# A change to a kernel

A Trainium2 kernel in raw Bass. Each change is traced through the code before it is run; then its result is given, and at the end why.

## The inputs

From the reference program:

~~~python
kernel_name = 'mk_adaln_ffn_d4_seqx_r8_fb1cd3'
~~~

The reference program's inputs, by name, type and shape:

~~~text
x: float32 [4, 256, 256]
fside_BxSxS_0: float32 [4, 256, 256]
cond_512: float32 [4, 64]
L0_cond_w: float32 [256]
L0_cond_u: float32 [256]
L0_ffn_w_gate: float32 [1024, 256]
L0_ffn_w_up: float32 [1024, 256]
L0_ffn_w_down: float32 [256, 1024]
L1_cond_w: float32 [256]
L1_cond_u: float32 [256]
L1_ffn_rw1: float32 [256, 128]
L1_ffn_rw2: float32 [128, 8]
L1_ffn_w1: float32 [8, 256, 1024]
L1_ffn_b1: float32 [8, 1024]
L1_ffn_w2: float32 [8, 1024, 256]
L1_ffn_b2: float32 [8, 256]
L2_cond_w: float32 [256]
L2_cond_u: float32 [256]
L2_ffn_wq_gate: int32 [704, 256]
L2_ffn_s_gate: float32 [704]
L2_ffn_wq_up: int32 [704, 256]
L2_ffn_s_up: float32 [704]
L2_ffn_wq_down: int32 [256, 704]
L2_ffn_s_down: float32 [256]
L3_cond_w: float32 [256]
L3_cond_u: float32 [256]
L3_ffn_ln_w: float32 [256]
L3_ffn_ln_b: float32 [256]
L3_ffn_W1: float32 [1024, 256]
L3_ffn_b1: float32 [1024]
L3_ffn_W2: float32 [256, 1024]
L3_ffn_b2: float32 [256]
~~~

## The kernel

This version passes the check below. Parts that the changes do not touch are left out, as marked.

~~~python
from contextlib import ExitStack
import concourse.bass as bass
from concourse import mybir
P = 128
ALU = mybir.AluOpType
ACT = mybir.ActivationFunctionType
F32 = mybir.dt.float32
F32R = mybir.dt.float32r
BF16 = mybir.dt.bfloat16
I32 = mybir.dt.int32
I16 = mybir.dt.int16
# ... lines 12 to 17 stand in the diff
    T = NT // P
    KC = C // P
    L = 4
    H0 = 1024
    HC0 = H0 // P
    E = A["moe_w1"].shape[0]
# ... lines 24 to 30 left out
    RING = 3
    TILES = 2 * NT // P + E - 1
    with ExitStack() as ctx:
        def sb(name, shape, dt=F32):
            return ctx.enter_context(nc.sbuf_tensor(name, shape, dt))
        def sem(name):
            return ctx.enter_context(nc.semaphore(name))
        x = sb("x", [P, T, C])
        with nc.sbuf_tensor("y2r", [P, 2, 2, KC, 256], F32R) as y2r:
            pass
# ... lines 41 to 48 stand in the diff
        nf, nb, df, db, gv = (scr[:, i * NT:(i + 1) * NT] for i in range(5))
        decay = scr[:, 5 * NT:6 * NT + 1]
        template = scr[:, 6 * NT + 8:7 * NT + 9]
        ratio = sb("ratio", [P, 2, KC, NT])
        yT = sb("yT", [P, KC, NT])
# ... lines 54 to 57 left out
        cond = sb("cond", [P, B, A["cond"].shape[1]])
        tf = sb("tf", [P, 4, B])
        identf = sb("identf", [P, P])
# ... lines 61 to 67 stand in the diff
        wd = big[:, 4096:6144].rearrange("p (c n) -> p c n", c=HC0)
        wgu_t = big[:, 6144:8192].bitcast(BF16).rearrange("p (m k h) -> p m k h", m=2, k=KC)
        wd_t = big[:, 8192:9216].bitcast(BF16).rearrange("p (c n) -> p c n", c=HC0)
# ... lines 71 to 74 left out
        y0t = ratio[:, 0].rearrange("p k t -> p (k t)").rearrange("p (t c) -> p t c", t=T)
        rt1 = ratio[:, 1].rearrange("p k t -> p (k t)").rearrange("p (t c) -> p t c", t=T)
        dc = [w3T[:, k].bitcast(F32) for k in range(2)]
        r0 = [big[:, 13312:14336], big[:, 14336:15360], yT[:, 0], yT[:, 0]]
        swept = [(df, db, nf, nb), (yT[:, 0], yT[:, 1], big[:, 11264:12288], big[:, 12288:13312])]
        swept += [swept[0], swept[0]]
        gv0 = [gv, big[:, 15360:16384], gv, gv]
        decay0 = [decay, big[:, 9216:9216 + NT + 1], decay, decay]
        silu0 = big[:, 15360:16384].rearrange("p (b n) -> p b n", b=2)
        W2_AT = KC * HI
        EW = W2_AT + IC * C
# ... lines 86 to 109 left out
        gl3 = [big[:, 8704 + 512 * j:9216 + 512 * j].bitcast(BF16) for j in range(2)]
        m3 = big[:, 9728:10752]
        q3 = [big[:, 10752 + 512 * j:11264 + 512 * j].bitcast(BF16) for j in range(2)]
# ... lines 113 to 119 stand in the diff
        amax = small[:, 8:16]
        r_ = small[:, 16:24]
        ax = small[:, 24:32]
        kq = small[:, 32:40]
        fx = small[:, 40:56].rearrange("p (m t) -> p m t", m=2)
        wsum = small[:, 56:59]
        wmean = small[:, 59:62]
        wscale = small[:, 62:65]
        rw1 = sb("rw1", [P, KC, P])
        rw2 = sb("rw2", [P, E])
# ... lines 130 to 136 stand in the diff
        zeros = sb("zeros", [P, C])
        tri = sb("tri", [P, P])
        Y1 = nc.dram_tensor("token_rows", (1 + NT, C), F32, kind="Internal").ap()
        YT = nc.dram_tensor("choice_rows", (1 + 2 * NT + E, C), F32, kind="Internal").ap()
# ... lines 141 to 188 left out
        NAMES = """zeroed ld_sgu ld_v ld_small ld_w ld_w3 ld_cb y1_ready y1_tr cum_ready
            table_ready rowo_ready xt_ready xt_copy h1_ready ld_b2
            yo_ready ld_v1 ld_wgu ld_wd ld_x ld_router ld_l2 ld_l3rows consts iota_done
            act_step dve_step pool_step tf_sum tf_ready tf2_ready decay_ready sx_ready ek_raw ek_ready ekv_ready clamped euk_ready
            ratio_ready gv0_ready swept den_ps num_ps dc_ready n3_taken r0_ready num_used wabs wabs_sum wscale_ready w_ternary y0_ready
            stat_sq stat_max stat_tok pow_ready scale_ready q_magic q_tr qT_ready gu_ready
            silu_ready z_ready sq2 amax2 rms2_in rms2_pow scale2 q2_magic q2_tr q2T_ready
            down_ready q2T_last x_l0 sig1 yT_ready rh_ready rh_gelu logits lg_shift lg_exp last_gelu last_sum last_ps last_row  masks_ready             gate_ready gcT_tr gcT_ready ps1_ready ps2_ready bias_ready l1_done             w3q w3t w3_copy l2_int xt2_tr sig2 y2_ready y2h_ready y2T_ready gu2_ready silu2_ready h2_ready down2 x_l2             r3_tr r3_copy sig3 y3_ready var3 pow3 hq3 hq3_tr hq3T u3_ready a3_ready g3_ready q3_ready
            q3_tr q3T_ready d3_ready ob_ready x_done stored w3_copy2 r3_copy2 bias_added br_ready b1_ready ld_b1 b1_turned b1s_ready w1_ready y1_stored a_ready b_ready rows_ps rows_ready ek_free zero_row""".split()
        s = {n: sem(n) for n in NAMES}
# ... lines 199 to 204 stand in the diff
        for p in range(G):
            turns += [(p, c, m) for c in range(HP2) for m in range(2)]
            if p == 0:
                turns += ["x1", "x2"]
            elif p == 1:
# ... lines 210 to 223 left out
        def tile_cols(i):
            return slice(i * P, (i + 1) * P)
# ... lines 226 to 231 left out
        def transpose_w3(pe, te):
            pe.wait_ge(s["w3q"], 2)
            for b in range(4):
                bank = ps[b][:].bitcast(BF16)
                for j in range(8):
                    if b < 2:
                        src = w3q[:, 0, j * C + b * P:j * C + (b + 1) * P]
                    else:
                        c, k = 4 * (b - 2) + j // 2, j % 2
                        src = w3q[:, 1, k * H3:(k + 1) * H3].rearrange("p (i r) -> p r i", r=HC3)[:, c]
# ... lines 242 to 244 left out
        def _(sp):
            sp.dma_start(cond[:], A["cond"].unsqueeze(0).to_broadcast([P, B, A["cond"].shape[1]])).then_inc(s["ld_small"], 16)
# ... lines 247 to 259 left out
            sp.dma_start(Y1[0:1, :], zeros[0:1, :]).then_inc(s["zero_row"], 16)
            sp.wait_ge(s["x_l0"], T)
            sp.dma_start(b1r, A["moe_b1"]).then_inc(s["ld_b1"], 16)
            for e in range(E):
# ... lines 264 to 270 left out
                at = (e % RING) * EW
# ... lines 272 to 280 left out
            sp.dma_start(cb[0:E - 1, :], YT[1 + 2 * NT:2 * NT + E, :]).then_inc(s["ld_cb"], 16)
            sp.wait_ge(s["ratio_ready"], 4)
            sp.wait_ge(s["ps1_ready"], 2 * TILES)
            for p in range(1, G):
                for k in range(2):
                    at = 1 + k * NT + 2 * p * P
                    sp.dma_start(yr[k][:, 2 * p:2 * p + 2], YT[at:at + 2 * P, :].rearrange("(t p) c -> p t c", p=P)).then_inc(ld_yr[p], 16)
# ... lines 288 to 293 left out
        def _(pool):
            gp = nc.gpsimd
            steps = [0]
            def link(ins):
                steps[0] += 1
                ins.then_inc(s["pool_step"], 1)
                pool.wait_ge(s["pool_step"], steps[0])
            gp.memset(zeros[:], 0.0).then_inc(s["zeroed"], 1)
            gp.memset(tri[:], 1.0)
# ... lines 303 to 312 stand in the diff
            link(gp.iota(cand[:, 0, :].bitcast(I32), pattern=[[1, E]], base=0, channel_multiplier=0))
            gp.tensor_copy(iota_e, cand[:, 0, :].bitcast(I32))
            link(gp.iota(crow_i[:].bitcast(I32), pattern=[[0, 1]], base=0, channel_multiplier=1))
            gp.tensor_copy(iota_p[:, 0:1], crow_i[:].bitcast(I32))
            link(gp.iota(rowi[:, 0:1].bitcast(I32), pattern=[[0, 1]], base=1, channel_multiplier=1))
            gp.tensor_copy(iota_p[:, 1:2], rowi[:, 0:1].bitcast(I32))
            link(gp.iota(xg[:, 0, 0:P].bitcast(I32), pattern=[[1, P]], base=0, channel_multiplier=0))
            gp.tensor_copy(iota_r[:], xg[:, 0, 0:P].bitcast(I32))
            link(gp.iota(xg[:, 1, 0:2 * T].bitcast(I32), pattern=[[1, 2 * T]], base=0, channel_multiplier=0))
            gp.tensor_copy(iota_i[:], xg[:, 1, 0:2 * T].bitcast(I32).rearrange("p (k t) -> p k t", k=2))
            link(gp.iota(table[:, 0:TILES], pattern=[[1, TILES]], base=0, channel_multiplier=0))
            gp.tensor_copy(iota_t[:], table[:, 0:TILES])
            gp.affine_select(out=tri[:], in_=tri[:], compare_op=ALU.is_gt, fill=0.0, base=0,
                             pattern=[[1, P]], channel_multiplier=-1)
            gp.memset(reset.rearrange("p (e t) -> p e t", t=T)[:, :, 0:1], 0.0)
# ... lines 328 to 335 stand in the diff
                gp.tensor_tensor(dst, src, pexp[:, 0:dst.shape[1]], ALU.pow).then_inc(dst_sem, 1)
            power(0, s["stat_tok"], 1, r_, ss, s["pow_ready"])
            for q in range(T // 2):
                power(q, s["rms2_in"], q + 1, r_[:, 2 * q:2 * q + 2], ss[:, 2 * q:2 * q + 2], s["rms2_pow"])
            for b in range(T // 2):
                pool.wait_ge(s["y1_ready"], b + 1)
                gp.dma_start(Y1[1 + 2 * b * P:1 + (2 * b + 2) * P, :].rearrange("(t p) c -> p t c", p=P),
# ... lines 343 to 346 left out
            def bias_term(n):
# ... lines 348 to 353 left out
                elif n == 4:
                    gp.tensor_copy(br[96:P], brf[96:P]).then_inc(s["br_ready"], 1)
# ... lines 356 to 358 left out
                else:
                    part = slice(64, P) if n == 1 else slice(96, P)
                    link(gp.tensor_tensor(brf[part], brf[part], br[part], ALU.subtract))
            for j in range(TILES + 5):
# ... lines 363 to 378 left out
                if j >= 5:
                    pool.wait_ge(s["yo_ready"], j - 4)
                    gp.indirect_dma_start(out=YT, out_offset=bass.IndirectOffsetOnAxis(ap=rowo[:, j - 5:j - 4], axis=0),
                                          in_=yo[:, (j - 5) % 2], in_offset=None).then_inc(yg_stored[(j - 5) % 2], 16)
            for p in range(G):
                power(p, s["var3"], p + 1, r_[:, 2 * p:2 * p + 2], ss[:, 2 * p:2 * p + 2], s["pow3"])
        @block.scalar
        def _(act):
            sc = nc.scalar
            steps = [0]
            def link(ins):
# ... lines 390 to 395 stand in the diff
            act.wait_ge(s["tf_sum"], 1)
            sc.activation(tf[:, 1], tf[:, 0], ACT.Exp).then_inc(s["tf_ready"], 1)
            def exp_k(k):
                act.wait_ge(s["ek_raw"], k + 1)
                sc.activation(ek[:, k], ek[:, k], ACT.Exp).then_inc(s["ek_ready"], 1)
            def euk(n):
                act.wait_ge(s["clamped"], n + 1)
                sc.activation(g[:, (n // KC) % 2, n % KC], g[:, (n // KC) % 2, n % KC], ACT.Exp).then_inc(s["euk_ready"], 1)
            def decay_of(n):
                if n >= 2:
# ... lines 406 to 417 stand in the diff
                link(sc.activation(src, src, ACT.Identity, bias=magic[:, 0:1], scale=wscale[:, m:m + 1]))
                sc.activation(dst, src, ACT.Sign, bias=magic[:, 1:2]).then_inc(s["w_ternary"], 1)
            exp_k(0)
            act.wait_ge(s["tf2_ready"], 1)
            act.wait_ge(s["consts"], 1)
            for b in range(B):
                ins = sc.activation(decay[:, b * S + 1:(b + 1) * S], tf[:, 2, b:b + 1].to_broadcast([P, S - 1]), ACT.Copy,
                                    scale=ew[:, 0, 0:1])
# ... lines 426 to 431 stand in the diff
            decay_of(1)
            euk(1)
            act.wait_ge(s["ld_wgu"], 32)
            act.wait_ge(s["ld_wd"], 16)
            for m in range(3):
                src = wgu[:, m] if m < 2 else wd
# ... lines 438 to 468 stand in the diff
                    act.wait_ge(s["gu_ready"], n + 1)
                    if n >= 2:
                        act.wait_ge(s["z_ready"], n - 1)
                    sc.activation(silu0[:, n % 2], ps[6 - 2 * (n % 2)][:], ACT.Silu,
                                  scale=fx[:, 0, i:i + 1]).then_inc(s["silu_ready"], 1)
# ... lines 474 to 478 left out
            def offset(i):
                act.wait_ge(s["scale2"], i // 2 + 1)
                sc.activation(z[:, i % 4], z[:, i % 4], ACT.Identity, bias=magic[:, 0:1],
                              scale=kq[:, i:i + 1]).then_inc(s["q2_magic"], 1)
            def evict(i):
                for h in range(2):
# ... lines 485 to 487 left out
                    sc.activation(q2T[i % 2][:, 4 * h:4 * h + 4], ps[h][:].rearrange("p (c t) -> p c t", c=4),
                                  ACT.Identity, bias=magic[:, 1:2]).then_inc(s["q2T_ready"], 1)
            for p in range(T // 2):
                a, b = 2 * p, 2 * p + 1
                silu(a)
# ... lines 493 to 498 stand in the diff
                if p >= 1:
                    evict(a - 2)
                square(b)
                if p == T // 2 - 1:
                    sc.preload_act_table_set("natural_log_exp_and_others")
                if p >= 1:
# ... lines 505 to 511 stand in the diff
            sc.preload_act_table(ACT.Sigmoid)
            for i in range(T):
                act.wait_ge(s["x_l0"], i + 1)
                sc.activation(y1[:, i], x[:, i], ACT.Sigmoid).then_inc(s["sig1"], 1)
            for h in range(2):
                for k in range(KC):
                    act.wait_ge(s["y1_tr"], 2 * h + k + 1)
                    sc.activation(yT[:, k, h * 512:(h + 1) * 512], ps[4 + 2 * h + k][:], ACT.Copy).then_inc(s["yT_ready"], 1)
# ... lines 520 to 523 left out
            sc.activation(pr, lg, ACT.Exp).then_inc(s["lg_exp"], 1)
            for n in range(4, 2 * L):
                euk(n)
            def copy_gcT(h):
                act.wait_ge(s["gcT_tr"], h + 1)
                sc.activation(gcT[:, h * 512:(h + 1) * 512], ps[6][0:2 * E, :], ACT.Copy).then_inc(s["gcT_ready"], 1)
            def copy_w1(j):
                at = act.value_load(table[0:1, j:j + 1], min_val=0, max_val=(RING - 1) * EW)
# ... lines 532 to 537 left out
                sc.activation(w1c[j % 3], big[:, bass.ds(at, W2_AT)], ACT.Copy).then_inc(s["w1_ready"], 1)
# ... lines 539 to 541 left out
            sc.activation(b1s, ps[5][:, 0:IC * (TILES + 1)].rearrange("p (c j) -> p c j", c=IC), ACT.Copy).then_inc(s["b1s_ready"], 1)
            def copy_xT(j):
# ... lines 544 to 546 left out
                sc.activation(ygT[:, j % 2].rearrange("p k t -> p (k t)"), ps[0][:, 0:C], ACT.Copy).then_inc(s["xt_copy"], 1)
            def gelu_tile(j):
                if j >= 2:
                    act.wait_ge(s["ps2_ready"], j - 1)
                for c in range(IC):
                    if c % 4 == 0:
                        act.wait_ge(s["ps1_ready"], 2 * j + c // 4 + 1)
                    ins = sc.activation(hT[j % 2][:, c], ps[1 + 2 * (j % 2) + c // 4][:, (c % 4) * P:(c % 4 + 1) * P], ACT.Gelu,
                                        bias=b1s[:, c, j:j + 1])
                    if c % 4 == 3:
                        ins.then_inc(s["h1_ready"], 1)
            def store_yo(j):
# ... lines 559 to 561 left out
                sc.activation(yo[:, j % 2], ps[5 + 2 * (j % 2)][:, 0:C], ACT.Copy).then_inc(s["yo_ready"], 1)
# ... lines 563 to 600 left out
            sc.activation(last_w2[0:E, :], ps[6][0:E, 0:C], ACT.Copy).then_inc(s["last_row"], 1)
            store_yo(TILES - 1)
            for b in range(2, 4):
                act.wait_ge(s["w3t"], b + 1)
                sc.activation(w3T[:, 1, (b - 2) * 1024:(b - 1) * 1024], ps[b][:].bitcast(BF16), ACT.Copy).then_inc(s["w3_copy2"], 1)
            for b in range(2, 4):
                act.wait_ge(s["r3_tr"], b + 1)
                sc.activation(r3t[:, 2 * b:2 * b + 2].rearrange("p t c -> p (t c)"), ps[4 + b][:], ACT.Copy).then_inc(s["r3_copy2"], 1)
# ... lines 609 to 611 left out
            for k in range(2):
                act.dma_start(yr[k][:, 0:2], YT[1 + k * NT:1 + k * NT + 2 * P, :].rearrange("(t p) c -> p t c", p=P)).then_inc(ld_yr[0], 16)
            def sigmoid_l2(p):
                act.wait_ge(s["xt2_tr"], p + 1)
                sc.activation(yT[:, :, 256 * p:256 * (p + 1)], bank_of(f"x{p}")[:].rearrange("p (k t) -> p k t", k=KC),
                              ACT.Sigmoid).then_inc(s["sig2"], 1)
            def head_y2(p):
# ... lines 619 to 621 left out
                sc.activation(y2r[:, p % 2, 0], yT[:, :, 256 * p:256 * (p + 1)], ACT.Copy).then_inc(s["y2h_ready"], 1)
            def sigmoid_l3(p):
# ... lines 624 to 626 left out
                sc.activation(y3[p % 2], x[:, 2 * p:2 * p + 2].rearrange("p t c -> p (t c)"), ACT.Sigmoid).then_inc(s["sig3"], 1)
            def silu_l2(p, c):
# ... lines 629 to 632 left out
                for j in range(2):
                    ins = sc.activation(silu2[n % 3][:, 256 * j:256 * j + 256], bank_of((p, c, 0))[:, 256 * j:256 * j + 256], ACT.Silu,
                                        scale=sgu[:, 0, 2 * c + j:2 * c + j + 1])
                ins.then_inc(s["silu2_ready"], 1)
            def copy_hqT(p):
                act.wait_ge(s["hq3_tr"], p + 1)
                sc.activation(hqT[p % 2], ps[6][:].bitcast(BF16)[:, 0:512].rearrange("p (k t) -> p k t", k=KC),
                              ACT.Copy).then_inc(s["hq3T"], 1)
            def copy_u3(i):
                for h in range(2):
# ... lines 643 to 645 left out
                    sc.activation(a3[i % 2][:, h * 512:(h + 1) * 512], ps[4 + h][:], ACT.Copy).then_inc(s["a3_ready"], 1)
# ... lines 647 to 651 left out
            def copy_q3T(i):
# ... lines 653 to 655 left out
                sc.activation(q3T[i % 2], turn_bank[i][:].bitcast(BF16).rearrange("p (c t) -> p c t", c=HC3),
                              ACT.Copy).then_inc(s["q3T_ready"], 1)
            def copy_last(h):
                act.wait_ge(s["q3_tr"], T + h)
                act.wait_ge(s["d3_ready"], T - 2)
                sc.activation(q3T[(T - 1) % 2][:, 4 * h:4 * h + 4], last_bank[h][:].bitcast(BF16)[:, 0:4 * P].rearrange("p (c t) -> p c t", c=4),
                              ACT.Copy).then_inc(s["q3T_ready"], 1)
            def copy_ob(i):
# ... lines 664 to 666 left out
                sc.activation(ob[:, i % 4], ps[7][:, 0:C], ACT.Copy).then_inc(s["ob_ready"], 1)
# ... lines 668 to 732 left out
        def _(dve):
            ve = nc.vector
            steps = [0]
            def link(ins):
                steps[0] += 1
                ins.then_inc(s["dve_step"], 1)
                dve.wait_ge(s["dve_step"], steps[0])
            def clamp(n):
                l, k = n // KC, n % KC
                ve.tensor_scalar(g[:, l % 2, k], v[:, k], wu[:, 1, l, k:k + 1], 30.0, ALU.add, ALU.min).then_inc(s["clamped"], 1)
            dve.wait_ge(s["ld_small"], 32)
            link(ve.tensor_reduce(tf[:, 0], cond[:], AX.X, ALU.add))
            ve.tensor_scalar(tf[:, 0], tf[:, 0], -1.0, 80.0, ALU.mult, ALU.min).then_inc(s["tf_sum"], 1)
            dve.wait_ge(s["ld_v"], 16)
            ve.tensor_scalar(ek[:, 0], v[:, 0], 30.0, None, ALU.min).then_inc(s["ek_raw"], 1)
# ... lines 748 to 750 left out
            ve.tensor_scalar(tf[:, 2], tf[:, 1], 0.5, 0.5, ALU.mult, ALU.add).then_inc(s["tf2_ready"], 1)
            clamp(0)
            dve.wait_ge(s["ld_v1"], 16)
            ve.tensor_scalar(ek[:, 1], v[:, 1], 30.0, None, ALU.min).then_inc(s["ek_raw"], 1)
            clamp(1)
            ve.tensor_scalar(tf[:, 0], tf[:, 1], -0.2, -0.8, ALU.mult, ALU.add).then_inc(s["tf2_ready"], 1)
            ve.tensor_scalar(tf[:, 3], tf[:, 1], 0.2, 0.8, ALU.mult, ALU.add)
            def sweep(n, of_den, back=None):
                k = n % KC
                dve.wait_ge(s["decay_ready"], n + 1)
                if of_den:
                    dve.wait_ge(s["ek_ready"], k + 1)
                    if n >= 2:
                        dve.wait_ge(s["den_ps"], n - 1 if n == 2 else 3)
                else:
                    dve.wait_ge(s["ekv_ready"], k + 1)
                    if n >= 2:
                        dve.wait_ge(s["num_ps"], n - 1 if n == 2 else 3)
                src = (ek if of_den else ekv)[:, k]
                fwd, bwd = swept[n][0:2] if of_den else swept[n][2:4]
# ... lines 771 to 778 stand in the diff
            def make_gv(n):
                dve.wait_ge(s["euk_ready"], n + 1)
# ... lines 781 to 797 stand in the diff
                for h in range(2):
                    c = slice(h * 512, (h + 1) * 512)
# ... lines 800 to 822 stand in the diff
                link(ve.tensor_tensor(df, df, db[:], ALU.add))
                link(ve.tensor_tensor(num, num, nb[:], ALU.add))
                link(ve.tensor_tensor(df, df, gk, ALU.add))
# ... lines 826 to 829 left out
                link(ve.reciprocal(df, df))
                for b in range(B):
                    c = slice(b * S, (b + 1) * S)
                    ins = ve.scalar_tensor_tensor(num[:, c], df[:, c], tf[:, 3, b:b + 1], num[:, c], ALU.mult, ALU.mult)
                ins.then_inc(s["ratio_ready"], 1)
                dve.wait_ge(s["ratio_ready"], n - 3)
            sweep(0, True)
            make_ekv(0)
            make_gv(0)
# ... lines 839 to 883 stand in the diff
                                 ps[4 + (q + 2) % 4][:].rearrange("p (k t) -> p k t", k=KC), MAGIC, None,
                                 ALU.subtract).then_inc(s["qT_ready"], 1)
            def gate_z(i):
                for h in range(2):
# ... lines 888 to 891 left out
                    ve.scalar_tensor_tensor(z[:, i % 4, h * 512:(h + 1) * 512], ps[7 - 2 * (n % 2)][:],
                                            fx[:, 1, i:i + 1], silu0[:, n % 2], ALU.mult, ALU.mult).then_inc(s["z_ready"], 1)
            def amax_z(i):
                dve.wait_ge(s["z_ready"], 2 * i + 2)
                ve.tensor_reduce(amax[:, i:i + 1], z[:, i % 4], AX.X, ALU.max,
                                 apply_absolute_value=True).then_inc(s["amax2"], 1)
            def floor_n3(h):
                dve.wait_ge(s["den_ps"], 4 + h)
# ... lines 900 to 922 stand in the diff
                if p == 1:
                    sweep(2, False, back=True)
                elif p == 2:
                    sweep(3, True, back=False)
                elif p == 3:
                    floor_n3(0)
                    sweep(3, False, back=False)
# ... lines 930 to 940 stand in the diff
                    floor_n3(1)
# ... lines 942 to 959 stand in the diff
            add_down(dve, ve, T - 1)
            for b in range(T // 2):
                dve.wait_ge(s["sig1"], 2 * b + 2)
                if b == 0:
                    dve.wait_ge(s["n3_taken"], 3)
                elif b == 2:
                    rt1_n3(1)
                    dve.wait_ge(s["n3_taken"], 4)
                yb = y1[:, 2 * b:2 * b + 2]
                ve.tensor_tensor(yb, yb, rt1[:, 2 * b:2 * b + 2], ALU.mult).then_inc(s["y1_ready"], 1)
# ... lines 970 to 979 left out
            ve.tensor_tensor(lg, l_ps, rmax.unsqueeze(2).to_broadcast([P, T, E]), ALU.subtract).then_inc(s["lg_shift"], 1)
# ... lines 981 to 1067 left out
            for m in range(2):
# ... lines 1069 to 1074 left out
                ve.tensor_tensor(w3q[:, m].rearrange("p (n j) -> p n j", j=32), w3v, half, ALU.subtract).then_inc(s["w3q"], 1)
# ... lines 1076 to 1086 left out
            for c in range(IC):
                at = (E - 1) % RING * EW + W2_AT + c * C
# ... lines 1089 to 1119 left out
            def rest_y2(p):
# ... lines 1121 to 1124 left out
                ve.tensor_tensor(y2r[:, p % 2, 1], yT[:, :, c], y2r[:, p % 2, 0].bitcast(F32), ALU.subtract).then_inc(s["y2T_ready"], 1)
# ... lines 1126 to 1199 left out
            low, high = slice(0, HC3 // 2), slice(HC3 // 2, HC3)
# ... lines 1201 to 1222 left out
                mark(("unit", i), ve.tensor_scalar(unit_of(i).bitcast(I16).rearrange("p (n q) -> p n q", q=4),
                                                   top_of(i).bitcast(I16).unsqueeze(2).to_broadcast(by_block), 7.0 * 128, 6.0 * 128,
                                                   ALU.max, ALU.subtract))
# ... lines 1226 to 1381 left out
        @block.tensor
        def _(pe):
# ... lines 1384 to 1409 stand in the diff
            add_all(4, 1, True)
# ... lines 1411 to 1421 stand in the diff
                if n >= 2:
                    pe.wait_ge(s["z_ready"], n - 1)
                for m in range(2):
                    for k in range(KC):
                        ins = te.matmul(ps[6 + m - 2 * (n % 2)][:], q0T[:, k, tile_cols(i)],
# ... lines 1427 to 1443 left out
            def down(i):
# ... lines 1445 to 1450 left out
                elif i == 0:
                    pe.wait_ge(s["w_ternary"], 3)
# ... lines 1453 to 1473 stand in the diff
                a, b = 2 * p, 2 * p + 1
                gate_up(b, 0)
# ... lines 1476 to 1482 stand in the diff
                if p < T // 2 - 1:
                    gate_up(a + 2, 0)
# ... lines 1485 to 1487 left out
                if p == 1:
                    pe.wait_ge(s["num_used"], 3)
                down(a - 2)
                down(b - 2)
                if p == 2:
# ... lines 1493 to 1509 stand in the diff
                        ins = te.transpose(ps[bank + i // 2][:, (i % 2) * C + k * P:(i % 2) * C + (k + 1) * P],
                                           ratio[:, l % 2, k, tile_cols(i)], identf[:])
# ... lines 1512 to 1532 left out
            te.matmul(ps[7][:, 0:2 * T * E], onesf[:], small[:, 320:448], start=True, stop=True).then_inc(s["cum_ready"], 1)
# ... lines 1534 to 1576 left out
            for j in range(TILES):
                at = pe.value_load(table[0:1, j:j + 1], min_val=0, max_val=(RING - 1) * EW)
# ... lines 1579 to 1596 left out
            te.matmul(ps[6][0:E, 0:C], last_e[:, 0], last_w2[:], start=True, stop=True).then_inc(s["last_ps"], 1)
# ... lines 1598 to 1610 left out
            def bias(p):
# ... lines 1612 to 1624 left out
            def gate_up_l2(p, c, m):
# ... lines 1626 to 1628 left out
                for part in range(2):
                    if c == 0 and m == 0:
                        pe.wait_ge(s["y2T_ready" if part else "y2h_ready"], p + 1)
# ... lines 1632 to 1657 left out
            def up_l3(i):
                pe.wait_ge(s["hq3T"], i // 2 + 1)
                for h in range(2):
# ... lines 1661 to 1667 left out
                    te.matmul(ps[4 + h][:], pick[:], b1t[:, h * 512:(h + 1) * 512], start=False, stop=True).then_inc(s["u3_ready"], 1)
# ... lines 1669 to 1681 left out
            def down_l3(i):
# ... lines 1683 to 1689 left out
                te.matmul(ps[7][:, 0:C], pick[:], br[:, H3:H3 + C], start=False, stop=True).then_inc(s["d3_ready"], 1)
# ... lines 1691 to 1766 left out
def kernel(**inputs):
# ... lines 1768 to 1771 left out
    B, S, C = a["x"].shape
# ... lines 1773 to 1812 left out
~~~

## The check

Each version is built for the chip and then run in the instruction-level simulator with its race detector on. The run must end, and the outputs must be finite and agree with the reference within bounds. A version can fail by a data race, a semaphore race, a deadlock, NaN or inf, wrong values, a read of memory that it has not written, or a refusal by the build. The simulator fills memory that was never written with NaN and refuses most reads of bytes that still belong to an earlier tile.

## Change 1, to the kernel above

~~~diff
--- before.py
+++ after.py
@@ -12,6 +12,8 @@
 U32 = mybir.dt.uint32
 AX = mybir.AxisListType
 MAGIC = 1.5 * 2.0 ** 23
+LN_TINY = 2.0 ** -60
+LN_FLOOR = 18.420680743952367
 def bass_adaln_ffn_stack(nc: bass.Bass, A, out: bass.AP):
     B, S, C = A["x_bsc"].shape[0], 256, 256
     NT = B * S
@@ -41,8 +43,9 @@
         v = sb("v", [P, KC, NT])
         with nc.sbuf_tensor("qgu", [P, 2, KC, HQ], F32R) as qgu:
             pass
-        ek = sb("ek", [P, KC, NT])
-        ekv = sb("ekv", [P, KC, NT])
+        ek_pad = sb("ek", [P, KC, NT + 8])
+        ekv_pad = sb("ekv", [P, KC, NT + 8])
+        ek, ekv = ek_pad[:, :, 0:NT], ekv_pad[:, :, 0:NT]
         g = sb("g", [P, 2, KC, NT])
         y1 = sb("y1", [P, T, C])
         scr = sb("scr", [P, 7360])
@@ -61,7 +64,8 @@
         identb = sb("identb", [P, P], BF16)
         pick = sb("pick", [P, P], BF16)
         onesf = sb("onesf", [P, P])
-        magic = sb("magic", [P, 2])
+        magic = sb("magic", [P, 4])
+        identt = sb("identt", [P, B, P])
         w3T = sb("w3T", [P, 2, KC * H3], BF16)
         ps = [ctx.enter_context(nc.psum_tensor(f"bank{i}", [P, 512], F32)) for i in range(8)]
         wgu = big[:, 0:4096].rearrange("p (m k h) -> p m k h", m=2, k=KC)
@@ -113,7 +117,7 @@
         q3T = [big[:, 11776 + 512 * j:12288 + 512 * j].bitcast(BF16).rearrange("p (c t) -> p c t", c=HC3) for j in range(2)]
         ob = big[:, 12800:13312].bitcast(BF16).rearrange("p (t c) -> p t c", t=4)
         b1t = big[:, 13312:13824].bitcast(BF16)
-        w3nat = [ek[:].rearrange("p k t -> p (k t)"), ekv[:].rearrange("p k t -> p (k t)")]
+        w3nat = [w[:].rearrange("p k t -> p (k t)")[:, 0:KC * NT] for w in (ek_pad, ekv_pad)]
         w3q = v[:].rearrange("p k t -> p (k t)").bitcast(BF16).rearrange("p (m n) -> p m n", m=2)
         r3t = g[:, 1].rearrange("p k t -> p (k t)").rearrange("p (t c) -> p t c", t=T)
         ss = small[:, 0:8]
@@ -130,7 +134,6 @@
         cb = sb("cb", [2 * E, C])
         xg = sb("xg", [P, 3, C])
         ygT = sb("ygT", [P, 2, KC, P])
-        nident = ygT[:, 0, 0]
         yo = sb("yo", [P, 2, C])
         squares0 = [xg[:, j // 2].bitcast(BF16)[:, (j % 2) * C:(j % 2 + 1) * C] for j in range(6)] + \
                    [yo[:, 0].bitcast(BF16)[:, j * C:(j + 1) * C] for j in range(2)]
@@ -199,6 +202,8 @@
         ld_xg = [sem(f"ld_xg_{i}") for i in range(3)]
         yg_stored = [sem(f"yg_stored_{i}") for i in range(2)]
         ld_yr = [sem(f"ld_yr_{p}") for p in range(G)]
+        s["fx_ready"] = sem("fx_ready")
+        s["identt_ready"] = sem("identt_ready")
         block = ctx.enter_context(nc.Block())
         HP2 = HC2 // 2
         turns = ["x0"]
@@ -303,10 +308,13 @@
             gp.memset(reset, 1.0)
             gp.memset(fresh, 1.0)
             gp.memset(identf[:], 0.0)
-            gp.memset(nident, 0.0)
             gp.memset(onesf[:], 1.0)
             gp.memset(magic[:, 0:1], MAGIC)
             gp.memset(magic[:, 1:2], -MAGIC)
+            gp.memset(magic[:, 2:3], LN_TINY)
+            gp.memset(magic[:, 3:4], LN_FLOOR)
+            gp.memset(ek_pad[:, :, NT:NT + 1], 0.0)
+            gp.memset(ekv_pad[:, :, NT:NT + 1], 0.0)
             gp.memset(pexp, -0.5)
             for w in (decay0[0], decay0[1], template):
                 gp.memset(w[:, 0:NT + 1:S], 0.0)
@@ -328,8 +336,6 @@
             gp.memset(fresh.rearrange("p (t e) -> p t e", e=E)[:, :, 0:1], 0.0).then_inc(s["iota_done"], 1)
             link(gp.affine_select(out=identf[:], in_=identf[:], compare_op=ALU.not_equal, fill=1.0, base=0,
                                   pattern=[[-1, P]], channel_multiplier=1))
-            gp.affine_select(out=nident, in_=nident, compare_op=ALU.not_equal, fill=-1.0, base=0,
-                             pattern=[[-1, P]], channel_multiplier=1)
             gp.tensor_copy(identb[:], identf[:]).then_inc(s["consts"], 1)
             def power(i, src_sem, n, dst, src, dst_sem):
                 pool.wait_ge(src_sem, n)
@@ -390,6 +396,7 @@
                 steps[0] += 1
                 ins.then_inc(s["act_step"], 1)
                 act.wait_ge(s["act_step"], steps[0])
+            sc.preload_act_table_set("natural_log_exp_and_others")
             act.wait_ge(s["ld_small"], 32)
             link(sc.activation(ew[:], wu[:, 0], ACT.Exp))
             link(sc.activation(ew[:], ew[:], ACT.Exp, scale=-1.0))
@@ -406,12 +413,16 @@
                     act.wait_ge(s["swept"], 4 if n == 2 else 12)
                 sc.activation(decay0[n], template, ACT.Copy, scale=ew[:, n // KC, n % KC:n % KC + 1]).then_inc(s["decay_ready"], 1)
             def invert(n):
-                if n < 3:
-                    act.wait_ge(s["dc_ready"], n + 1)
-                else:
-                    act.wait_ge(s["n3_taken"], 2)
-                link(sc.activation(r0[n], dc[n % 2], ACT.Ln))
-                sc.activation(r0[n], r0[n], ACT.Exp, scale=-1.0).then_inc(s["r0_ready"], 1)
+                act.wait_ge(s["den_ps"], n + 1)
+                for h in range(2):
+                    ins = sc.activation(r0[n][:, h * 512:(h + 1) * 512], ps[4 * (n % 2) + h][:], ACT.Ln, bias=magic[:, 2:3])
+                link(ins)
+                link(sc.activation(r0[n], r0[n], ACT.Relu, bias=magic[:, 3:4]))
+                sc.activation(r0[n], r0[n], ACT.Exp, bias=magic[:, 3:4], scale=-1.0).then_inc(s["r0_ready"], 1)
+            def invert_last():
+                act.wait_ge(s["n3_taken"], 2)
+                link(sc.activation(r0[3], dc[1], ACT.Ln))
+                sc.activation(r0[3], r0[3], ACT.Exp, scale=-1.0).then_inc(s["r0_ready"], 1)
             def ternary(m):
                 src = wgu[:, m] if m < 2 else wd
                 dst = wgu_t[:, m] if m < 2 else wd_t
@@ -426,6 +437,10 @@
             ins.then_inc(s["decay_ready"], 1)
             exp_k(1)
             euk(0)
+            act.wait_ge(s["tf2_ready"], 2)
+            for b in range(B):
+                ins = sc.activation(identt[:, b], identf[:], ACT.Copy, scale=tf[:, 0, b:b + 1])
+            ins.then_inc(s["identt_ready"], 1)
             for b in range(B):
                 ins = sc.activation(template[:, b * S + 1:(b + 1) * S], tf[:, 2, b:b + 1].to_broadcast([P, S - 1]), ACT.Copy)
             link(ins)
@@ -438,31 +453,27 @@
                 dst = wgu_t[:, m] if m < 2 else wd_t
                 ins = sc.activation(dst, src, ACT.Abs, accum_out=wsum[:, m:m + 1])
             ins.then_inc(s["wabs"], 1)
+            invert(0)
             act.wait_ge(s["ld_x"], 16)
-            link(sc.activation(y0t, x[:], ACT.Sigmoid))
-            act.wait_ge(s["tf2_ready"], 2)
-            for b in range(B):
-                yb = y0t[:, 2 * b:2 * b + 2]
-                sc.activation(yb, yb, ACT.Copy, scale=tf[:, 0, b:b + 1]).then_inc(s["sx_ready"], 1)
+            sc.activation(y0t, x[:], ACT.Sigmoid).then_inc(s["sx_ready"], 1)
             sc.preload_act_table_set("natural_log_exp_and_others")
-            invert(0)
+            invert(1)
+            euk(2)
             act.wait_ge(s["wscale_ready"], 1)
             ternary(0)
             decay_of(2)
-            invert(1)
-            euk(2)
             ternary(1)
-            euk(3)
             act.wait_ge(s["y0_ready"], KC)
             for i in range(T):
                 sc.activation(squares0[i], y0t[:, i], ACT.Square, accum_out=ss[:, i:i + 1]).then_inc(s["stat_sq"], 1)
-            ternary(2)
             act.wait_ge(s["scale_ready"], 1)
             for i in range(T):
                 sc.activation(y0t[:, i], y0t[:, i], ACT.Identity, bias=magic[:, 0:1],
                               scale=kq[:, i:i + 1]).then_inc(s["q_magic"], 1)
+            euk(3)
             invert(2)
             sc.preload_act_table(ACT.Silu)
+            act.wait_ge(s["fx_ready"], 1)
             def silu(i):
                 for h in range(2):
                     n = 2 * i + h
@@ -493,6 +504,8 @@
                 if p >= 1:
                     offset(a - 2)
                 silu(b)
+                if p == 0:
+                    ternary(2)
                 if p >= 1:
                     offset(b - 2)
                 square(a)
@@ -505,7 +518,7 @@
                     evict(b - 2)
                 if p == 1:
                     decay_of(3)
-            invert(3)
+            invert_last()
             for i in (T - 2, T - 1):
                 offset(i)
             evict(T - 2)
@@ -771,8 +784,9 @@
                 if not back:
                     ve.tensor_tensor_scan(fwd, decay0[n][:, 0:NT], src, 0.0, ALU.mult, ALU.add).then_inc(s["swept"], 1)
                 if back is not False:
-                    ve.tensor_tensor_scan(bwd[:, ::-1], decay0[n][:, NT:0:-1], src[:, ::-1], 0.0,
-                                          ALU.mult, ALU.add).then_inc(s["swept"], 1)
+                    ahead = (ek_pad if of_den else ekv_pad)[:, k, NT:0:-1]
+                    ve.tensor_tensor_scan(bwd[:, ::-1], ahead, decay0[n][:, NT:0:-1], 0.0,
+                                          ALU.add, ALU.mult).then_inc(s["swept"], 1)
             def make_ekv(k):
                 dve.wait_ge(s["ek_ready"], k + 1)
                 ve.tensor_tensor(ekv[:, k], ek[:, k], v[:, k], ALU.mult).then_inc(s["ekv_ready"], 1)
@@ -781,17 +795,21 @@
                 if n >= 2:
                     dve.wait_ge(s["num_ps"], 1 if n == 2 else 3)
                 ve.tensor_tensor(gv0[n], g[:, n // KC, n % KC], v[:, n % KC], ALU.mult).then_inc(s["gv0_ready"], 1)
-            def floor_ps(n):
-                dve.wait_ge(s["den_ps"], n + 1)
-                for h in range(2):
-                    ins = ve.tensor_scalar(dc[n % 2][:, h * 512:(h + 1) * 512], ps[4 * (n % 2) + h][:], 1e-8, None, ALU.max)
-                ins.then_inc(s["dc_ready"], 1)
-                dve.wait_ge(s["dc_ready"], n + 1)
             def newton(n):
                 dve.wait_ge(s["r0_ready"], n + 1)
                 d = dc[n % 2]
-                link(ve.tensor_tensor(d, d, r0[n], ALU.mult))
+                for h in range(2):
+                    c = slice(h * 512, (h + 1) * 512)
+                    ins = ve.scalar_tensor_tensor(d[:, c], ps[4 * (n % 2) + h][:], 1e-8, r0[n][:, c], ALU.max, ALU.mult)
+                ins.then_inc(s["dc_ready"], 1)
+            def newton_end(n):
+                dve.wait_ge(s["dc_ready"], n + 1)
+                d = dc[n % 2]
                 link(ve.scalar_tensor_tensor(d, d, 2.0, r0[n], ALU.subtract, ALU.mult))
+            def newton_last():
+                dve.wait_ge(s["r0_ready"], 4)
+                link(ve.tensor_tensor(dc[1], dc[1], r0[3], ALU.mult))
+                link(ve.scalar_tensor_tensor(dc[1], dc[1], 2.0, r0[3], ALU.subtract, ALU.mult))
             def y0_of(n):
                 d = dc[n]
                 dve.wait_ge(s["num_ps"], n + 1)
@@ -800,23 +818,22 @@
                     ins = ve.tensor_tensor(d[:, c], d[:, c], ps[4 * n + 2 + h][:], ALU.mult)
                 ins.then_inc(s["num_used"], 1)
                 dve.wait_ge(s["num_used"], n + 1)
-                dve.wait_ge(s["sx_ready"], B)
+                dve.wait_ge(s["sx_ready"], 1)
                 yk = y0t[:, :, n * P:(n + 1) * P]
                 ve.tensor_tensor(yk, yk, d.rearrange("p (t c) -> p t c", t=T), ALU.mult).then_inc(s["y0_ready"], 1)
-            def rt1_of(n, b, src):
+            def rt1_of(n, h, bank):
                 c = slice((n % KC) * P, (n % KC + 1) * P)
-                return ve.scalar_tensor_tensor(rt1[:, 2 * b:2 * b + 2, c], dc[n % 2][:, b * 256:(b + 1) * 256].rearrange("p (t c) -> p t c", t=2),
-                                               tf[:, 0, b:b + 1], src.rearrange("p (t c) -> p t c", t=2), ALU.mult, ALU.mult)
+                return ve.tensor_tensor(rt1[:, 4 * h:4 * h + 4, c], dc[n % 2][:, h * 512:(h + 1) * 512].rearrange("p (t c) -> p t c", t=4),
+                                        bank[:].rearrange("p (t c) -> p t c", t=4), ALU.mult)
             def late_ratio(n):
                 l, k = n // KC, n % KC
                 num, gk = ratio[:, l % 2, k], g[:, l % 2, k]
                 link(ve.tensor_scalar(decay[:], template[:], ew[:, l, k:k + 1], None, ALU.mult))
                 ve.tensor_tensor_scan(df, decay[:, 0:NT], ek[:, k], 0.0, ALU.mult, ALU.add)
-                ve.tensor_tensor_scan(db[:, ::-1], decay[:, NT:0:-1], ek[:, k, ::-1], 0.0, ALU.mult, ALU.add)
+                ve.tensor_tensor_scan(db[:, ::-1], ek_pad[:, k, NT:0:-1], decay[:, NT:0:-1], 0.0, ALU.add, ALU.mult)
                 ve.tensor_tensor_scan(num, decay[:, 0:NT], ekv[:, k], 0.0, ALU.mult, ALU.add)
-                ve.tensor_tensor_scan(nb[:, ::-1], decay[:, NT:0:-1], ekv[:, k, ::-1], 0.0, ALU.mult, ALU.add)
+                link(ve.tensor_tensor_scan(nb[:, ::-1], ekv_pad[:, k, NT:0:-1], decay[:, NT:0:-1], 0.0, ALU.add, ALU.mult))
                 dve.wait_ge(s["euk_ready"], n + 1)
-                link(ve.tensor_tensor(gk, gk, ek[:, k], ALU.subtract))
                 ins = ve.tensor_tensor(gv, gk, v[:, k], ALU.mult)
                 if n == 2 * L - 1:
                     ins.then_inc(s["ek_free"], 1)
@@ -839,45 +856,46 @@
             sweep(0, False)
             sweep(1, True)
             make_ekv(1)
+            make_gv(1)
             dve.wait_ge(s["wabs_sum"], 1)
             link(ve.tensor_scalar(wmean, ps[7][:, 0:3], 1.0 / (C * H0), 1e-5, ALU.mult, ALU.max))
             ve.reciprocal(wscale, wmean).then_inc(s["wscale_ready"], 1)
-            floor_ps(0)
-            make_gv(1)
+            clamp(2)
             sweep(1, False)
             newton(0)
+            newton_end(0)
             y0_of(0)
-            floor_ps(1)
-            clamp(2)
-            clamp(3)
-            sweep(2, True, back=False)
             newton(1)
+            newton_end(1)
             y0_of(1)
             dve.wait_ge(s["y0_ready"], KC)
             for h in range(2):
                 ve.tensor_reduce(amax[:, 4 * h:4 * h + 4], y0t[:, 4 * h:4 * h + 4], AX.X, ALU.max,
                                  apply_absolute_value=True).then_inc(s["stat_max"], 1)
+            def int_scale(c):
+                link(ve.tensor_scalar(kq[:, c], amax[:, c], 1e-8, 1.0 / 127.0, ALU.max, ALU.mult))
+                return ve.reciprocal(kq[:, c], kq[:, c])
+            def norm_max_of(c):
+                link(ve.tensor_tensor(ax[:, c], amax[:, c], r_[:, c], ALU.mult))
+                link(ve.tensor_scalar(ax[:, c], ax[:, c], 1e-5, None, ALU.max))
+            def down_scale(p):
+                c = slice(2 * p, 2 * p + 2)
+                dve.wait_ge(s["rms2_pow"], p + 1)
+                norm_max_of(c)
+                link(ve.tensor_scalar(fx[:, 1, c], ax[:, c], 1.0 / 127.0, wmean[:, 2:3], ALU.mult, ALU.mult))
+            dve.wait_ge(s["stat_max"], 2)
+            int_scale(slice(0, T)).then_inc(s["scale_ready"], 1)
+            clamp(3)
+            sweep(2, True, back=False)
             dve.wait_ge(s["stat_sq"], T)
             ve.tensor_scalar(ss, ss, 1.0 / C, 1e-6, ALU.mult, ALU.add).then_inc(s["stat_tok"], 1)
             sweep(2, True, back=True)
-            dve.wait_ge(s["stat_max"], 2)
-            dve.wait_ge(s["pow_ready"], 1)
-            def int8_scale(c, m_in):
-                link(ve.tensor_tensor(ax[:, c], amax[:, c], r_[:, c], ALU.mult))
-                link(ve.tensor_scalar(ax[:, c], ax[:, c], 1e-5, None, ALU.max))
-                ve.tensor_scalar(fx[:, 1, c], ax[:, c], 1.0 / 127.0, wmean[:, m_in:m_in + 1], ALU.mult, ALU.mult)
-                link(ve.reciprocal(kq[:, c], ax[:, c]))
-                link(ve.tensor_scalar(kq[:, c], kq[:, c], 127.0, None, ALU.mult))
             def evict_last():
                 for h in range(2):
                     dve.wait_ge(s["q2_tr"], 2 * (T - 1) + h + 1)
                     dve.wait_ge(s["down_ready"], T - 2)
                     ve.tensor_scalar(q2T[(T - 1) % 2][:, 4 * h:4 * h + 4], ps[h][:].rearrange("p (c t) -> p c t", c=4),
                                      MAGIC, None, ALU.subtract).then_inc(s["q2T_last"], 1)
-            int8_scale(slice(0, T), 1)
-            ve.tensor_scalar(fx[:, 0], ax[:], 1.0 / 127.0, wmean[:, 0:1], ALU.mult, ALU.mult)
-            ve.tensor_tensor(kq[:], kq[:], r_[:], ALU.mult).then_inc(s["scale_ready"], 1)
-            floor_ps(2)
             def q0T_of(q):
                 dve.wait_ge(s["q_tr"], q + 1)
                 ve.tensor_scalar(q0T[:, :, q * 256:(q + 1) * 256],
@@ -900,23 +918,27 @@
                 ve.tensor_scalar(dc[1][:, h * 512:(h + 1) * 512], ps[3][:], 1e-8, None, ALU.max).then_inc(s["n3_taken"], 1)
             def rt1_n3(h):
                 dve.wait_ge(s["num_ps"], 4 + h)
-                for b in (2 * h, 2 * h + 1):
-                    ins = rt1_of(3, b, ps[3 if h == 0 else 6][:, (b % 2) * 256:(b % 2 + 1) * 256])
-                ins.then_inc(s["n3_taken"], 1)
-            sweep(2, False, back=False)
+                rt1_of(3, h, ps[3 if h == 0 else 6]).then_inc(s["n3_taken"], 1)
             q0T_of(0)
             q0T_of(1)
             q0T_of(2)
             q0T_of(3)
+            dve.wait_ge(s["pow_ready"], 1)
+            norm_max_of(slice(0, T))
+            ve.tensor_scalar(fx[:, 0], ax[:], 1.0 / 127.0, wmean[:, 0:1], ALU.mult, ALU.mult)
+            ve.tensor_scalar(fx[:, 1], ax[:], 1.0 / 127.0, wmean[:, 1:2], ALU.mult, ALU.mult).then_inc(s["fx_ready"], 1)
             make_gv(2)
+            sweep(2, False, back=False)
+            dve.wait_ge(s["fx_ready"], 1)
             dve.wait_ge(s["ld_x"], 16)
             for p in range(T // 2):
                 a, b = 2 * p, 2 * p + 1
                 c = slice(a, a + 2)
                 gate_z(a)
                 if p == 0:
-                    dve.wait_ge(s["r0_ready"], 3)
-                    link(ve.tensor_tensor(dc[0], dc[0], r0[2], ALU.mult))
+                    newton(2)
+                else:
+                    down_scale(p - 1)
                 if p >= 2:
                     add_down(dve, ve, a - 4)
                     add_down(dve, ve, a - 3)
@@ -930,11 +952,15 @@
                 gate_z(b)
                 amax_z(a)
                 amax_z(b)
-                if p == 1:
+                dve.wait_ge(s["amax2"], 2 * p + 2)
+                int_scale(c).then_inc(s["scale2"], 1)
+                if p == 0:
+                    newton_end(2)
+                elif p == 1:
                     dve.wait_ge(s["num_ps"], 3)
-                    for j in range(B):
-                        ins = rt1_of(2, j, ps[2 + j // 2][:, (j % 2) * 256:(j % 2 + 1) * 256])
-                    ins.then_inc(s["num_used"], 1)
+                    rt1_of(2, 0, ps[2])
+                    rt1_of(2, 1, ps[3]).then_inc(s["num_used"], 1)
+                    make_gv(3)
                 elif p == 2:
                     sweep(3, True, back=True)
                 elif p == 3:
@@ -942,18 +968,11 @@
                     sweep(3, False, back=True)
                 dve.wait_ge(s["sq2"], 2 * p + 2)
                 ve.tensor_scalar(ss[:, c], ss[:, c], 1.0 / H0, 1e-6, ALU.mult, ALU.add).then_inc(s["rms2_in"], 1)
-                if p == 0:
-                    link(ve.scalar_tensor_tensor(dc[0], dc[0], 2.0, r0[2], ALU.subtract, ALU.mult))
-                elif p == 1:
-                    make_gv(3)
-                dve.wait_ge(s["amax2"], 2 * p + 2)
-                dve.wait_ge(s["rms2_pow"], p + 1)
-                int8_scale(c, 2)
-                ve.tensor_tensor(kq[:, c], kq[:, c], r_[:, c], ALU.mult).then_inc(s["scale2"], 1)
             add_down(dve, ve, T - 4)
             add_down(dve, ve, T - 3)
             dve.wait_ge(s["n3_taken"], 2)
-            newton(3)
+            newton_last()
+            down_scale(T // 2 - 1)
             evict_last()
             rt1_n3(0)
             add_down(dve, ve, T - 2)
@@ -1384,26 +1403,29 @@
             te = nc.tensor
             def add_up(bank, n, part, of_den, tiles):
                 k = n % KC
-                plus, minus = ((g[:, n // KC, k], ek[:, k]) if of_den else (gv0[n], ekv[:, k]))
                 fwd, bwd = swept[n][0:2] if of_den else swept[n][2:4]
                 if part == 0:
-                    pe.wait_ge(s["ek_ready" if of_den else "ekv_ready"], k + 1)
-                elif part == 1:
                     pe.wait_ge(s["euk_ready" if of_den else "gv0_ready"], n + 1)
                 else:
-                    pe.wait_ge(s["swept"], 4 * n + (part - 1) + (0 if of_den else 2))
-                src, unit = ((minus, nident), (plus, identf[:]), (fwd, identf[:]), (bwd, identf[:]))[part]
+                    pe.wait_ge(s["swept"], 4 * n + part + (0 if of_den else 2))
+                src = (g[:, n // KC, k] if of_den else gv0[n], fwd, bwd)[part]
                 for i in tiles:
                     at = i - tiles[0]
-                    ins = te.matmul(ps[bank + at // 4][:, (at % 4) * P:(at % 4 + 1) * P], src[:, tile_cols(i)], unit,
-                                    start=(part == 0 and at % 4 == 0), stop=(part == 3 and at % 4 == 3))
-                if part == 3:
+                    ins = te.matmul(ps[bank + at // 4][:, (at % 4) * P:(at % 4 + 1) * P], src[:, tile_cols(i)],
+                                    identf[:] if of_den else identt[:, i * P // S],
+                                    start=(part == 0 and at % 4 == 0), stop=(part == 2 and at % 4 == 3))
+                if part == 2:
                     ins.then_inc(s["den_ps" if of_den else "num_ps"], 1)
             def add_all(bank, n, of_den, tiles=tuple(range(T))):
-                for part in range(4):
+                for part in range(3):
                     add_up(bank, n, part, of_den, tiles)
+            def keep_clock(bank, n):
+                for _ in range(n):
+                    te.matmul(ps[bank][:], identb[:], zeros[:].bitcast(BF16), start=True, stop=True)
             pe.wait_ge(s["consts"], 1)
+            keep_clock(0, 8)
             add_all(0, 0, True)
+            pe.wait_ge(s["identt_ready"], 1)
             add_all(2, 0, False)
             pe.wait_ge(s["wabs"], 1)
             te.matmul(ps[7][:, 0:3], onesf[:], wsum, start=True, stop=True).then_inc(s["wabs_sum"], 1)
@@ -1411,11 +1433,7 @@
             pe.wait_ge(s["wscale_ready"], 1)
             add_all(6, 1, False)
             pe.wait_ge(s["dc_ready"], 1)
-            for part in range(3):
-                add_up(0, 2, part, True, tuple(range(T)))
-            pe.wait_ge(s["num_used"], 1)
-            add_up(2, 2, 0, False, tuple(range(T)))
-            add_up(0, 2, 3, True, tuple(range(T)))
+            add_up(0, 2, 0, True, tuple(range(T)))
             def gate_up(i, h):
                 n = 2 * i + h
                 pe.wait_ge(s["qT_ready"], max(2 * h + 2 if n < 2 else 4, i // 2 + 1))
@@ -1453,21 +1471,21 @@
                 for c in range(HC0):
                     ins = te.matmul(down_bank(i), q2T[i % 2][:, c], wd_t[:, c], start=(c == 0), stop=(c == HC0 - 1))
                 ins.then_inc(s["down_ready"], 1)
-            def keep_clock(bank, n):
-                for _ in range(n):
-                    te.matmul(ps[bank][:], identb[:], zeros[:].bitcast(BF16), start=True, stop=True)
             low, high = (0, 1, 2, 3), (4, 5, 6, 7)
             turn_y0(0)
+            add_up(0, 2, 1, True, tuple(range(T)))
             turn_y0(1)
             turn_y0(2)
             turn_y0(3)
+            add_up(0, 2, 2, True, tuple(range(T)))
             pe.wait_ge(s["w_ternary"], 2)
             gate_up(0, 0)
             gate_up(0, 1)
             gate_up(1, 0)
             gate_up(1, 1)
+            pe.wait_ge(s["num_used"], 1)
+            add_up(2, 2, 0, False, tuple(range(T)))
             add_up(2, 2, 1, False, tuple(range(T)))
-            add_up(2, 2, 2, False, tuple(range(T)))
             gate_up(2, 0)
             gate_up(2, 1)
             for p in range(1, T // 2):
@@ -1476,7 +1494,7 @@
                 gate_up(b, 1)
                 turn(a - 2)
                 if p == 1:
-                    add_up(2, 2, 3, False, tuple(range(T)))
+                    add_up(2, 2, 2, False, tuple(range(T)))
                 elif p == 3:
                     pe.wait_ge(s["n3_taken"], 1)
                     add_all(3, 3, True, high)
@@ -1493,17 +1511,16 @@
                     add_all(3, 3, True, low)
                 elif p == 3:
                     pe.wait_ge(s["n3_taken"], 2)
-                    for part in range(3):
+                    for part in range(2):
                         add_up(3, 3, part, False, low)
             turn(T - 2)
-            add_up(3, 3, 3, False, low)
+            add_up(3, 3, 2, False, low)
             turn(T - 1)
             add_up(6, 3, 0, False, high)
-            add_up(6, 3, 1, False, high)
             down(T - 2)
             down(T - 1)
+            add_up(6, 3, 1, False, high)
             add_up(6, 3, 2, False, high)
-            add_up(6, 3, 3, False, high)
             def ratio_to_tokens(l, bank, dst_sem):
                 for i in range(T):
                     for k in range(KC):
~~~

### Trace

1. Hunks in order.
 - Constants LN_TINY and LN_FLOOR are added.
 - ek and ekv become views of padded [P, KC, NT+8] tensors.
 - magic grows to 4 columns and identt [P, B, P] is new.
 - w3nat is re-derived from the padded tensors. nident (an alias of ygT) goes.
 - Semaphores fx_ready and identt_ready are added.
 - Pool: memsets of magic[2], magic[3] and pad column NT.
 - ACT: invert reads PSUM with Ln, Relu, Exp; invert_last is new; identt is built; sx_ready is raised once; euk, ternary and invert calls move; an fx_ready wait is added.
 - DVE: backward scans change operand order; floor_ps goes; newton is split; rt1_of works on 4 tiles; int8_scale is split into int_scale, norm_max_of and down_scale; late_ratio changes.
 - PE: add_up has 3 parts, identt is the moving operand for num, keep_clock moves up, and parts are reordered.

2. Is the new scan the same sum? The old one was `state*decay[t+1] + ek[t]`, and nident then subtracted ek once. The new one is `(ek[t+1] + state) * decay[t+1]`, so the token itself is excluded, while fwd includes it. fwd+bwd+g counts it once. First trip: index NT reads the pad (0.0) and decay[NT], a zeroed multiple of S. At t+1=256 the decay is 0 and the state resets. Index 1 gives bwd[0]. late_ratio drops `gk - ek` in both den and gv, which is consistent.

3. Who writes the pad column? Pool memsets it before the tensor_copy that raises consts. ACT waits for consts before producing decay, and each sweep waits for decay_ready. magic[2:4] is covered by the same wait.

4. w3nat takes words 0:2048 of each padded tensor, crossing the pad. The DMA may overwrite only after ek_free. ek_free sits on the gv multiply, and the last scan before it is now linked, so all four scans have finished. qgu shares the start address of ek_pad. w3nat[0] still spans bytes 0..8192, exactly one old tensor, so an 8192-byte first half of qgu would still end where it ended.

5. invert(n): ln(d+2^-60), then relu(.+18.42), then exp(18.42 - .), which is 1/max(d,1e-8). At d=0 the Ln is about -41.6, finite; Relu gives 0; Exp gives 1e8. DVE then computes max(d,1e-8)*r0 and (.-2)*r0 = -1/d. The sign is cancelled by tf[:,0], which is negative and now sits in identt.

6. identt: ACT waits tf2_ready 2, writes 4 blocks and raises the semaphore; PE waits before add_all(2,0,False). Tile i uses i*128//256: 0,0,1,1,2,2,3,3, and the high group uses 2..3. tf is the same on all partitions, so scaling the identity scales the token's num. y0t therefore no longer needs the tf scale, and sx_ready 1 matches its single increment. rt1_of(3,h) covers tiles 4h..4h+3, dc columns h*512.. and one whole bank; its shapes agree as [P,4,128].

7. Could PE overwrite banks 0,1 while they are read? ACT Ln reads them before r0_ready, and DVE newton(0) reads them before dc_ready 1; PE waits dc_ready 1 before add_up(0,2,0). For n=2 the readers are invert(2) and newton(2). The next users are transposes of z, which follow offset(0), then scale2 1, raised after newton(2) on the DVE queue; ACT's read precedes r0_ready 3. Banks 4,5 of n=1 are reused by turn_y0(2) and (3), whose data depends on q_magic, y0_ready and newton(1). The eight keep_clock matmuls on bank 0 precede the start=True of tile 0 in PE order, and identb and zeros are covered by consts.

8. Accumulation: part 0 starts at tile 0 and tile 4 only; other columns find clear bits and overwrite. The Trainium skill's PSUM page describes this for a single start per bank. The stop moved to part 2, at%4==3. Between add_up(0,2,0), (0,2,1) and (0,2,2), turn_y0 uses banks 6,7,4,5.

9. swept counts: n=0 reaches 4, n=1 reaches 8, den2 9,10, num2 11,12, den3 13,14, num3 15,16. PE waits 4n+part(+2): 9, 10, 11, 12, and for num3 15, 16. These agree.

10. Deadlock? PE add_up(0,2,0) needs euk_ready 3: ACT euk(2) follows invert(1), which needs den_ps 2; that needs swept 6 and euk 2, all earlier. clamp(2) precedes sweep(1,False). PE add_up(0,2,1) needs swept 9, after scale_ready and decay_ready 3; decay_of(2) is ahead of ACT's wait for y0_ready. swept 10 needs stat_sq 8, before ACT's scale_ready wait. invert(2) then gets den_ps 3. fx_ready comes after q0T_of(3), which needs q_tr 4; PE's add_up(0,2,2) follows turn_y0(3) and does not depend on fx_ready. gate_z(1) needs newton(2), r0_ready 3, already available. add_up(2,2,1) needs swept 11, issued before gate_z(0). In p=1 swept 12 comes before the `num_ps` 3 wait on DVE. No cycle closes.

11. Scales: kq = 127/max(amax,1e-8), equal to the old 127*r/(amax*r) away from the floor. fx[:,1,c] is rewritten by down_scale(p-1), after gate_z of those tiles and before their add_down at p+1; the last one precedes add_down(T-2). rms2_pow p needs only rms2_in p, from the end of trip p-1. ss is rewritten by square(0) after fx_ready, hence after pow_ready, so Pool's read of ss is over.

12. ternary(2) now runs after silu(1). Its src is big[4096:6144], its dst 8192..9216. down(0) waits w_ternary 3. Whether q0T, q2T or z share 4096:6144 is in left-out lines. Its wscale wait came earlier.

13. r0[0] at 13312 is written earlier; gv0[1] at 15360 is also written earlier, and PE consumes it before silu0. r0[2] = yT[:,0] follows den_ps 3, so den1's sweep there has been read. invert_last and newton_last keep the old n3_taken protocol.

14. Space grows by 128 + 8 + 2048 bytes per partition; the total cannot be formed. Operands are legal: one PSUM input per DVE instruction, and Pool touches only SBUF.

15. Every printed hazard closes. The riskiest new access is the direct PSUM read of den by both ACT and DVE, closed by r0_ready and then `pe.wait_ge(s["dc_ready"], 1)`. The remaining doubt is ternary(2) against unseen aliases of big, and space. The forecast is a pass.

Verdict before the run: it passes the check (chance of passing: 80 in 100).

### Result

The version passed the check. It also gave the right result on a Trainium2 chip.

## Why change 1 passed

A near version failed with a data race:

~~~text
RaceCondition: Single-core race (core 0)
READ(scr) without proper synchronization with prior op WRITE(scr) which is DVE instruction #213, but this READ is only synchronized with DVE instructions through #212.
Prior Instruction I-2376 : DVE TensorScalarPtr wait:S[dve_step]>=78 out=[dt.float32@scr_set+2048:[[7360, 128], [1, 1024]]] in=[dt.float32@scr_set+5120:[[7360, 128], [1, 1024]], 0, dt.float32@ek_set:[[2064, 128], [1, 1024]]] op0=AluOpType.mult reverse0=False op1=AluOpType.add reverse1=False apply_transpose=False is_tensor_scalar_addr=False is_scalar_tensor_tensor=True is_tensor_tensor_scan=True negate_second_output=False 
[cut]
~~~

From that version to this one:

~~~diff
--- before.py
+++ after.py
@@ -833,5 +833,5 @@
                 ve.tensor_tensor_scan(db[:, ::-1], ek_pad[:, k, NT:0:-1], decay[:, NT:0:-1], 0.0, ALU.add, ALU.mult)
                 ve.tensor_tensor_scan(num, decay[:, 0:NT], ekv[:, k], 0.0, ALU.mult, ALU.add)
-                ve.tensor_tensor_scan(nb[:, ::-1], ekv_pad[:, k, NT:0:-1], decay[:, NT:0:-1], 0.0, ALU.add, ALU.mult)
+                link(ve.tensor_tensor_scan(nb[:, ::-1], ekv_pad[:, k, NT:0:-1], decay[:, NT:0:-1], 0.0, ALU.add, ALU.mult))
                 dve.wait_ge(s["euk_ready"], n + 1)
                 ins = ve.tensor_tensor(gv, gk, v[:, k], ALU.mult)
~~~

The break was nearest in `late_ratio`. The change deletes `link(ve.tensor_tensor(gk, gk, ek[:, k], ALU.subtract))`. That line sat behind the four scans, and its `dve_step` wait was the only printed one between them and `link(ve.tensor_tensor(df, df, db[:], ALU.add))`. The change puts `link` on the last scan, into `nb`. Its wait covers the three scans queued before it, so `df`, `db`, `num` and `nb` are complete before they are read.

The near version differs only in lacking that `link`. Its message names DVE #213 as the prior write: out at `scr_set+2048`, which is `df`; inputs at 5120, which is `decay`, and `ek_set`; mult then add. That is the forward den scan. Its `S[dve_step]>=78` is likely the wait left by the linked `decay` scaling. The read was synchronized only through #212. The message is cut before the reader, which is likely the `df`+`db` add.

The deciding rule in this check: a same-engine read-after-write on VectorE needs a wait or an explicit drain; the Trainium skill's VectorE page says that DRAIN does not make it safe. The message reports such a same-engine read-after-write. The near version on a chip: not run.

The trace in hindsight. The result was reached without weighing the main risk. Step 2 saw the `gk - ek` line go and judged only the arithmetic, not the wait that left with it. Step 4 did note "the last scan before it is now linked", but used it only for `ek_free`, not for the `df`+`db` add. Step 15 called the PSUM read of den the riskiest access. Recounts hold: `swept` 9 to 16, and 128 + 8 + 2048 bytes. Step 4 on the extent of `qgu`, step 12 on aliases of `big`, and step 14 on the space total rested on left-out lines; the build and the pass settle them for this version.

To carry over. When an edit removes a linked Vector instruction, for read-after-write list every earlier unlinked write that its wait covered, and find the wait that now stands before the first read of each.
